# A change to a kernel

A Trainium2 kernel in Tile for eight cores. Each change is traced through the code before it is run; then its result is given, and at the end why.

## The inputs

From the reference program:

~~~python
kernel_name = 'mk_perceiver_d1_seqx_r2_d1a2cd'
~~~

The reference program's inputs, by name, type and shape, before any split over the cores:

~~~text
x: bfloat16 [8, 128, 512]
ctx_1024: bfloat16 [8, 2048, 512]
L0_xattn_Wq: bfloat16 [512, 512]
L0_xattn_Wk: bfloat16 [512, 512]
L0_xattn_Wv: bfloat16 [512, 512]
L0_xattn_Wo: bfloat16 [512, 512]
L0_attn_key: bfloat16 [1024, 2, 512]
L0_attn_value: bfloat16 [1024, 2, 512]
L0_attn_in_w: bfloat16 [1536, 512]
L0_attn_in_b: bfloat16 [1536]
L0_attn_out_w: bfloat16 [512, 512]
L0_attn_out_b: bfloat16 [512]
L0_ffn_router_w: bfloat16 [8, 512]
L0_ffn_w1: bfloat16 [8, 512, 2048]
L0_ffn_w2: bfloat16 [8, 2048, 512]
~~~

## The kernel

This version passes the check below. Parts that the changes do not touch are left out, as marked.

~~~python
from concourse import mybir
import concourse.bass as bass
from concourse.masks import make_identity
from concourse.kernels.custom_comms.mesh import (
    tile_mesh_allgather_device,
    tile_mesh_einops_device,
)
G8 = [list(range(8))]
BF = mybir.dt.bfloat16
F32 = mybir.dt.float32
F16 = mybir.dt.float16
I32 = mybir.dt.int32
U32 = mybir.dt.uint32
AF = mybir.ActivationFunctionType
OP = mybir.AluOpType
AX = mybir.AxisListType
CORES = ("core_a", "core_b", "hbm")
RND = 1536.0
EPS = 1e-5
CAP = 321
ISQ = 1.0 / (32.0 ** 0.5)
SLOTS = [(0, 128), (128, 128), (256, 65)]
def input_shard_spec():
    return {
        "x": (CORES, None, None),
        "ctx_1024": (CORES, None, None),
        "L0_ffn_w1": (CORES, None, None),
        "L0_ffn_w2": (CORES, None, None),
    }
PIECES = [(0, 256), (256, 256)]
def layer_norm(nc, sb, x, out, cst, tag, parts=1):
    w = 512 // parts
    st = sb.tile([128, parts, 6], F32, name="ln_st_" + tag)
    mv = sb.tile([128, 2], F32, name="ln_mv_" + tag)
    lv = sb.tile([128, 1], F32, name="ln_lv_" + tag)
    rs = sb.tile([128, 1], F32, name="ln_rs_" + tag)
    for i in range(parts):
        nc.vector.bn_stats(st[:, i, :], x[:, i * w : (i + 1) * w])
    nc.vector.bn_aggr(mv[:], st[:])
    nc.scalar.activation(lv[:], mv[:, 1:2], AF.Ln, bias=cst["eps"][:])
    nc.scalar.activation(rs[:], lv[:], AF.Exp, scale=-0.5)
    nc.vector.tensor_scalar(out=out, in0=x, scalar1=mv[:, 0:1], scalar2=rs[:], op0=OP.subtract, op1=OP.mult)
def all_max(tc, sb, ps, m, cols, cst, tag, warm=None):
    nc = tc.nc
    n, k = m.shape[1], len(cols)
    ag = sb.tile([128, 8, n], F32, name="gm_ag_" + tag)
    tile_mesh_allgather_device(tc, ag[:], m[:], "R p f -> S p R f", replica_groups=G8)
    mr = sb.tile([128, k], F32, name="gm_mr_" + tag)
    dg = sb.tile([128, k, 128], F32, name="gm_dg_" + tag)
    pb = ps.tile([128, k, 128], F32, name="gm_pb_" + tag, tag="tiny", bufs=1)
    for i, (a, b) in enumerate(cols):
        nc.vector.tensor_reduce(out=mr[:, i : i + 1], in_=ag[:, :, a:b], op=OP.max, axis=AX.XY)
    for i in range(k):
        nc.vector.tensor_scalar(out=dg[:, i, :], in0=cst["identf"][:], scalar1=mr[:, i : i + 1], scalar2=None, op0=OP.mult)
        nc.tensor.matmul(pb[:, i, :], lhsT=cst["ones128"][:], rhs=dg[:, i, :], start=True, stop=True)
    return pb
def keep_warm(nc, ps_tile, cst, n):
    for _ in range(n):
        nc.tensor.matmul(ps_tile, lhsT=cst["warm"][:, 0:128], rhs=cst["warm"][:, 0:128], start=True, stop=True, skip_group_check=True)
def constants(nc, cp):
    c = {}
    nc.scalar.preload_act_table_set("natural_log_exp_and_others")
    c["warm"] = cp.tile([128, 512], BF, name="warm")
    nc.vector.memset(c["warm"][:], 0.0)
    c["identf"] = cp.tile([128, 128], F32, name="identf")
    make_identity(nc, c["identf"][:])
    c["eps"] = cp.tile([128, 1], F32, name="eps")
    nc.vector.memset(c["eps"][:], EPS)
    c["rnd"] = cp.tile([128, 1], F32, name="rnd")
    nc.vector.memset(c["rnd"][:], RND)
    c["ones32"] = cp.tile([128, 32], BF, name="ones32")
    nc.vector.memset(c["ones32"][:], 1.0)
    c["ones1"] = cp.tile([1, 128], BF, name="ones1")
    nc.vector.memset(c["ones1"][:], 1.0)
    c["one8"] = cp.tile([128, 8], F32, name="one8")
    nc.vector.memset(c["one8"][:], 1.0)
    c["ident"] = cp.tile([128, 128], BF, name="ident")
    nc.vector.tensor_copy(c["ident"][:], c["identf"][:])
    c["ones128"] = cp.tile([128, 128], F32, name="ones128")
    nc.gpsimd.memset(c["ones128"][:], 1.0)
    c["mask_i"] = cp.tile([128, 128], I32, name="mask_i")
    nc.gpsimd.iota(c["mask_i"][:], pattern=[[-1, 128]], base=128, channel_multiplier=1)
    c["keyrow"] = cp.tile([128, 128], F32, name="keyrow")
    nc.gpsimd.iota(c["keyrow"][:], pattern=[[4, 4], [16, 8], [1, 4]], base=0, channel_multiplier=0, allow_small_or_imprecise_dtypes=True)
    c["slot"] = cp.tile([128, CAP], BF, name="slotiota")
    nc.gpsimd.iota(c["slot"][:], pattern=[[1, CAP]], base=-160, channel_multiplier=0, allow_small_or_imprecise_dtypes=True)
    c["iota8"] = cp.tile([128, 8], F32, name="iota8")
    nc.gpsimd.iota(c["iota8"][:], pattern=[[1, 8]], base=0, channel_multiplier=0, allow_small_or_imprecise_dtypes=True)
    return c
def late_constants(nc, cp, c):
    mi = c["mask_i"]
    nc.vector.tensor_single_scalar(out=mi[:], in_=mi[:], scalar=3, op=OP.bitwise_and)
    mf = cp.tile([128, 128], F32, name="mask_f")
    nc.vector.tensor_copy(mf[:], mi[:])
    c["mk"] = cp.tile([128, 128], BF, name="mk")
    c["mq"] = cp.tile([128, 128], BF, name="mq")
    nc.vector.memset(c["mk"][:], 0.0)
    nc.vector.memset(c["mq"][:], 0.0)
    nc.vector.tensor_scalar(out=c["mk"][0:4, :], in0=mf[0:4, :], scalar1=0.0, scalar2=None, op0=OP.is_equal)
    nc.vector.tensor_scalar(out=c["mq"][0:4, :], in0=mf[0:4, :], scalar1=0.0, scalar2=1e30, op0=OP.is_equal, op1=OP.mult)
    nc.vector.memset(c["mk"][32:33, :], 1.0)
    nc.vector.memset(c["mq"][32:33, :], -1e30)
    kr = c["keyrow"]
    kd = cp.tile([128, 128], F32, name="keydiag")
    nc.vector.tensor_mul(kd[:], kr[:], c["identf"][:])
    kc = cp.tile([128, 1], F32, name="keycol")
    nc.vector.reduce_sum(kc[:], kd[:], axis=AX.X)
    c["before"] = cp.tile([128, 128], BF, name="before")
    nc.vector.tensor_scalar(out=c["before"][:], in0=kr[:], scalar1=kc[:], scalar2=None, op0=OP.is_gt)
def load_my_weights(nc, ins, t, sb, pid):
    t["wn"] = sb.tile([128, 2, 512], BF, name="wn")
    in_w, out_w = ins["L0_attn_in_w"], ins["L0_attn_out_w"]
    nc.sync.dma_start(out=t["wn"][:, 0, :], in_=in_w[bass.ds(pid * 128, 128), :])
    nc.sync.dma_start(out=t["wn"][0:64, 1, :], in_=in_w[bass.ds(pid * 64 + 1024, 64), :])
    nc.sync.dma_start(out=t["wn"][64:128, 1, :], in_=out_w[bass.ds(pid * 64, 64), :])
def load_inputs(tc, ins, kp, sb, pid):
    nc = tc.nc
    t = {}
    def plain(name, shape, src, pool, eng=nc.sync):
        t[name] = pool.tile(shape, BF, name=name)
        eng.dma_start(out=t[name][:], in_=src)
    def trans(name, src, rows, parts, pool):
        t[name] = pool.tile([128, 4, rows], BF, name=name)
        n = rows // parts
        for i in range(parts):
            nc.sync.dma_start_transpose(out=t[name][:, :, i * n : (i + 1) * n], in_=src[i * n : (i + 1) * n, :])
    ctx = ins["ctx_1024"][0]
    plain("x", [128, 512], ins["x"][0], kp, nc.scalar)
    trans("WkT0", ins["L0_xattn_Wk"][0:256, :], 256, 1, sb)
    trans("ctxT0", ctx[0:256, :], 256, 1, sb)
    trans("WkT1", ins["L0_xattn_Wk"][256:512, :], 256, 1, sb)
    trans("ctxT1", ctx[256:512, :], 256, 1, sb)
    trans("WvT", ins["L0_xattn_Wv"][:, :], 512, 1, sb)
    trans("WqT", ins["L0_xattn_Wq"][:, :], 512, 1, sb)
    for c in range(2, 8):
        trans("ctxT%d" % c, ctx[256 * c : 256 * c + 256, :], 256, 1, sb)
        if c == 3:
            load_my_weights(nc, ins, t, sb, pid)
    trans("WoT", ins["L0_xattn_Wo"][:, :], 512, 1, sb)
    plain("rw", [8, 512], ins["L0_ffn_router_w"][:, :], kp)
    plain("ib", [1, 1536], ins["L0_attn_in_b"][:].unsqueeze(0), kp)
    plain("ob", [1, 512], ins["L0_attn_out_b"][:].unsqueeze(0), kp)
    t["w1"] = kp.tile([128, 4, 2048], BF, name="w1")
    t["w2"] = kp.tile([128, 16, 512], BF, name="w2")
    t["w1_src"] = ins["L0_ffn_w1"][0].rearrange("(k p) f -> p k f", p=128)
    t["w2_src"] = ins["L0_ffn_w2"][0].rearrange("(k p) f -> p k f", p=128)
    return t
def cross_attention(tc, t, kp, cp, sb, ps, cst, x1):
    nc = tc.nc
    W = Weights(tc, t, kp, sb, ps, cst)
    KT = [sb.tile([128, 4, 256], BF, name="KT%d" % c) for c in range(8)]
    V = [sb.tile([128, 512], BF, name="V%d" % i) for i in range(16)]
    QT = sb.tile([128, 4, 128], BF, name="QT")
    O = ps.tile([128, 4, 128], F32, name="O")
    den = ps.tile([128, 512], F32, name="den")
    PT, A = {}, {}
    rwT = kp.tile([128, 4, 8], BF, name="rwT")
    xn = sb.tile([128, 512], BF, name="xn")
    layer_norm(nc, sb, t["x"][:], xn[:], cst, "a")
    def k_group(c, gs):
        p = ps.tile([128, 512], F32, name="pk", tag="pj", bufs=2)
        for i, g in enumerate(gs):
            for e in range(4):
                nc.tensor.matmul(p[:, i * 256 : (i + 1) * 256], lhsT=t["WkT%d" % (g // 2)][:, e, g % 2 * 128 : g % 2 * 128 + 128], rhs=t["ctxT%d" % c][:, e, :], start=(e == 0), stop=(e == 3))
        nc.vector.tensor_copy(KT[c][:, gs[0] : gs[-1] + 1, :], p[:, 0 : 256 * len(gs)].rearrange("p (g k) -> p g k", g=len(gs)))
    def v_group(i):
        p = ps.tile([128, 512], F32, name="pv", tag="pj", bufs=2)
        o = (i % 2) * 128
        for e in range(4):
            nc.tensor.matmul(p[:], lhsT=t["ctxT%d" % (i // 2)][:, e, o : o + 128], rhs=t["WvT"][:, e, :], start=(e == 0), stop=(e == 3))
        nc.vector.tensor_copy(V[i][:], p[:])
    def scores(i):
        S = ps.tile([128, 4, 512], F32, name="S")
        o = (i % 2) * 128
        for g in range(4):
            for j in range(4):
                r = slice(32 * j, 32 * j + 32)
                nc.tensor.matmul(S[:, j, g * 128 : (g + 1) * 128], lhsT=KT[i // 2][r, g, o : o + 128], rhs=QT[r, g, :], start=True, stop=True)
        P = sb.tile([128, 4, 512], BF, name="P", bufs=6)
        nc.scalar.activation(P[:], S[:], AF.Exp, scale=ISQ)
        PT[i] = P
        if i % 2 and i < 12:
            A[i // 2] = sb.tile([128, 4, 512], BF, name="A", bufs=3)
            nc.gpsimd.tensor_tensor(out=A[i // 2][:], in0=PT[i - 1][:], in1=P[:], op=OP.add)
    def row_sum(src, first, last):
        for j in range(4):
            nc.tensor.matmul(den[32 * j : 32 * j + 32, :], lhsT=cst["ones32"][:], rhs=src[:, j, :], start=first, stop=last, skip_group_check=True)
    def av(i):
        P = PT[i]
        for g in range(4):
            for j in range(4):
                h = g * 4 + j
                nc.tensor.matmul(O[32 * j : 32 * j + 32, g, :], lhsT=V[i][:, 32 * h : 32 * h + 32], rhs=P[:, j, g * 128 : (g + 1) * 128],
                                 start=(i == 0 and g == 0), stop=(i == 15), skip_group_check=True)
        if i >= 12:
            row_sum(P, False, i == 15)
        if i % 2 and 5 <= i:
            p = (i - 5) // 2
            row_sum(A[p], p == 0, False)
    if True:
        wp = ps.tile([128, 512], F32, name="wp", tag="pj", bufs=2)
        for i in range(10):
            nc.tensor.matmul(wp[:], lhsT=cst["warm"][:, 0:128], rhs=cst["warm"][:], start=True, stop=True)
        k_group(0, (0, 1))
        k_group(0, (2, 3))
        pt = ps.tile([128, 4, 128], BF, name="pt_a", tag="pj", bufs=2)
        for e in range(4):
            nc.tensor.transpose(pt[:, e, :], xn[:, e * 128 : (e + 1) * 128], cst["ident"][:])
        xnT = sb.tile([128, 4, 128], BF, name="xnT")
        nc.vector.tensor_copy(xnT[:], pt[:])
        k_group(1, (0, 1))
        k_group(1, (2, 3))
        v_group(0)
        pq = ps.tile([128, 4, 128], F32, name="pq", tag="pj", bufs=2)
        for g in range(4):
            for e in range(4):
                nc.tensor.matmul(pq[:, g, :], lhsT=t["WqT"][:, e, g * 128 : (g + 1) * 128], rhs=xnT[:, e, :], start=(e == 0), stop=(e == 3))
        nc.vector.tensor_copy(QT[:], pq[:])
        v_group(1)
        work = [("k", c, (g,)) for c in range(2, 8) for g in range(4)]
        order = work[:2]
        for n in range(14):
            order += [("v", n + 2, None)] + work[2 * n + 2 : 2 * n + 4]
        cost = {"k": 1, "v": 2}
        total = sum(cost[k[0]] for k in order[:-1])
        done, adone, vdone, spent = 0, 0, 2, 0
        for i in range(16):
            if i == 3:
                W.max_send()
            scores(i)
            while i < 15 and adone < min(i, vdone - (1 if i < 14 else 0)):
                av(adone)
                adone += 1
            while done < len(order) and (i == 15 or (done < len(order) - 1 and spent < (i + 1) * total / 15)):
                kind, n, gs = order[done]
                if kind == "k":
                    k_group(n, gs)
                else:
                    v_group(n)
                    vdone += 1
                spent += cost[kind]
                done += 1
            if i == 1:
                late_constants(nc, cp, cst)
            if i == 7:
                W.max_spread()
            if i == 8:
                W.max_receive()
            if i == 8:
                prw = ps.tile([128, 4, 8], BF, name="prw", tag="pj", bufs=2)
                for e in range(4):
                    nc.tensor.transpose(prw[:, e, :], t["rw"][:, e * 128 : (e + 1) * 128], cst["ident"][0:8, 0:8])
                nc.vector.tensor_copy(rwT[:], prw[:])
            if i == 10:
                W.quantise()
                W.finish()
        while adone < 16:
            av(adone)
            adone += 1
        wp = ps.tile([128, 512], F32, name="wp", tag="pj", bufs=2)
        keep_warm(nc, wp[:, 0:128], cst, 30)
    lden = sb.tile([128, 512], F32, name="lden")
    rden = sb.tile([128, 512], F32, name="rden")
    nc.scalar.activation(lden[:], den[:], AF.Ln)
    nc.scalar.activation(rden[:], lden[:], AF.Exp, scale=-1.0)
    OT = sb.tile([128, 4, 128], BF, name="OT")
    nc.vector.tensor_tensor(out=OT[:], in0=O[:], in1=rden[:].rearrange("p (g q) -> p g q", g=4), op=OP.mult)
    po = ps.tile([128, 512], F32, name="po", tag="pj", bufs=2)
    for g in range(4):
        nc.tensor.matmul(po[:], lhsT=OT[:, g, :], rhs=t["WoT"][:, g, :], start=(g == 0), stop=(g == 3))
    keep_warm(nc, wp[:, 0:128], cst, 14)
    nc.vector.tensor_tensor(out=x1[:], in0=po[:], in1=t["x"][:], op=OP.add)
    return rwT, W
class Weights:
    def __init__(self, tc, t, kp, sb, ps, cst):
        self.tc, self.t, self.kp, self.sb, self.ps, self.cst = tc, t, kp, sb, ps, cst
        nc = tc.nc
        self.ws = kp.tile([128, 2], F32, name="ws")
        self.wi = kp.tile([128, 2], F32, name="wi")
        self.ws8 = kp.tile([128, 1], F32, name="ws8")
        self.wq = kp.tile([128, 8, 4, 256], BF, name="wq")
        self.brow = kp.tile([1, 1536], BF, name="brow")
    def max_send(self):
        nc, sb, t = self.tc.nc, self.sb, self.t
        wm = sb.tile([128, 2], F32, name="wm")
        for a in range(2):
            nc.vector.tensor_reduce(out=wm[:, a : a + 1], in_=t["wn"][:, a, :], op=OP.max, axis=AX.X, apply_absolute_value=True)
        ag = sb.tile([128, 8, 2], F32, name="wm_ag")
        last = ["WkT0", "WkT1", "WqT", "WvT", "WoT"] + ["ctxT%d" % c for c in range(8)]
        for k, name in enumerate(last):
            nc.gpsimd.tensor_copy(ag[:, k // 2, k % 2 : k % 2 + 1], t[name][:, 3, -1:])
        tile_mesh_allgather_device(self.tc, ag[:], wm[:], "R p f -> S p R f", replica_groups=G8)
        self.ag = ag
    def max_spread(self):
        nc, sb, ag, t = self.tc.nc, self.sb, self.ag, self.t
        mr = sb.tile([128, 2], F32, name="wm_mr")
        nc.vector.tensor_reduce(out=mr[:], in_=ag[:].rearrange("p r f -> p f r"), op=OP.max, axis=AX.X)
        dg = sb.tile([128, 2, 128], F32, name="wm_dg")
        for a in range(2):
            nc.vector.tensor_scalar(out=dg[:, a, :], in0=self.cst["identf"][:], scalar1=mr[:, a : a + 1], scalar2=None, op0=OP.mult)
        self.dg = dg
        for w in ("w1", "w2"):
            nc.vector.tensor_copy(t[w][:, 0, 0:2], mr[:])
            nc.sync.dma_start(out=t[w][:], in_=t[w + "_src"])
    def max_receive(self):
        nc, sb, dg = self.tc.nc, self.sb, self.dg
        pb = self.ps.tile([128, 256], F32, name="wm_pb", tag="pj", bufs=2)
        nc.tensor.matmul(pb[:], lhsT=self.cst["ones128"][:], rhs=dg[:].rearrange("p a q -> p (a q)"), start=True, stop=True)
        mx = sb.tile([128, 2], F32, name="wm_mx")
        nc.vector.tensor_reduce(out=mx[:, 0:1], in_=pb[:, 0:192], op=OP.max, axis=AX.X)
        nc.vector.tensor_reduce(out=mx[:, 1:2], in_=pb[:, 192:256], op=OP.max, axis=AX.X)
        nc.vector.tensor_scalar(out=self.ws[:], in0=mx[:], scalar1=1.0 / 127.0, scalar2=1e-8, op0=OP.mult, op1=OP.max)
        nc.vector.reciprocal(self.wi[:], self.ws[:])
        nc.vector.tensor_scalar(out=self.ws8[:], in0=self.ws[:, 0:1], scalar1=1e8, scalar2=None, op0=OP.mult)
    def quantise(self):
        nc, sb, t = self.tc.nc, self.sb, self.t
        pt = self.ps.tile([128, 4, 2, 128], BF, name="wq_pt", tag="pj", bufs=2)
        for a in range(2):
            for e in range(4):
                nc.tensor.transpose(pt[:, e, a, :], t["wn"][:, a, e * 128 : (e + 1) * 128], self.cst["ident"][:])
        h = sb.tile([128, 4, 256], F16, name="wq_h")
        pv = pt[:].rearrange("p e a i -> p e (a i)")
        for a, b, k in ((0, 192, 0), (192, 256, 1)):
            nc.vector.tensor_scalar(out=h[:, :, a:b], in0=pv[:, :, a:b], scalar1=self.wi[:, k : k + 1], scalar2=RND, op0=OP.mult, op1=OP.add)
        self.mine = sb.tile([128, 1024], BF, name="wq_mine")
        nc.vector.tensor_scalar(out=self.mine[:], in0=h[:].rearrange("p e i -> p (e i)"), scalar1=RND + 127.0, scalar2=RND, op0=OP.min, op1=OP.subtract)
        nc.gpsimd.tensor_scalar(out=self.brow[:], in0=t["ib"][:], scalar1=self.wi[0:1, 0:1], scalar2=None, op0=OP.mult)
    def finish(self):
        tile_mesh_allgather_device(self.tc, self.wq[:].rearrange("p r e i -> p r (e i)"), self.mine[:], "R p f -> S p R f", replica_groups=G8)
    def block(self, w, e, g):
        return self.wq[:, 4 * w + g, e, 0:128]
    def whole(self, w, e):
        return self.wq[:, :, e, 64 * w : 64 * w + 64]
def self_attention(tc, t, W, sb, ps, cst, y1, x2):
    nc = tc.nc
    ws, ws8, brow = W.ws, W.ws8, W.brow
    def tiny(name, dt=F32, n=1):
        return sb.tile([128, n], dt, name=name)
    wt = ps.tile([128, 4, 512], F32, name="wt", tag="SH")
    warm = lambda n: keep_warm(nc, wt[:, 0, 0:128], cst, n)
    m1 = tiny("m1", n=3)
    PX = [ps.tile([128, 512], F32, name="px%d" % w, tag="px%d" % w) for w in range(3)]
    warm(8)
    nc.tensor.matmul(PX[2][:], lhsT=cst["ones1"][:], rhs=brow[:, 1024:1536], start=True, stop=False)
    for w in range(2):
        for g in range(4):
            f0 = w * 512 + g * 128
            nc.tensor.matmul(PX[w][:, g * 128 : (g + 1) * 128], lhsT=brow[:, f0 : f0 + 128], rhs=cst["ones1"][:], start=(g == 0), stop=False, skip_group_check=True)
    warm(36)
    xn = sb.tile([128, 512], BF, name="xn2")
    layer_norm(nc, sb, y1[:], xn[:], cst, "b")
    pt = ps.tile([128, 4, 128], BF, name="pt_b", tag="tiny")
    for e in range(4):
        nc.tensor.transpose(pt[:, e, :], xn[:, e * 128 : (e + 1) * 128], cst["ident"][:])
    warm(6)
    xnT = sb.tile([128, 4, 128], BF, name="xnT2")
    nc.vector.tensor_copy(xnT[:], pt[:])
    for e in range(4):
        nc.tensor.matmul(PX[2][:], lhsT=xnT[:, e, :], rhs=W.whole(2, e), start=False, stop=(e == 3))
    nc.vector.tensor_reduce(out=m1[:, 2:3], in_=PX[2][:], op=OP.max, axis=AX.X, apply_absolute_value=True)
    for w in range(2):
        for g in range(4):
            for e in range(4):
                nc.tensor.matmul(PX[w][:, g * 128 : (g + 1) * 128], lhsT=W.block(w, e, g), rhs=xnT[:, e, :], start=False, stop=(e == 3), skip_group_check=True)
        nc.vector.tensor_reduce(out=m1[:, w : w + 1], in_=PX[w][:], op=OP.max, axis=AX.X, apply_absolute_value=True)
    warm(20)
    c1 = all_max(tc, sb, ps, m1, [(0, 3), (0, 1)], cst, "1")
    warm(36)
    g1, g1q = tiny("g1"), tiny("g1q")
    nc.vector.tensor_reduce(out=g1[:], in_=c1[:, 0, :], op=OP.max, axis=AX.X)
    rg = tiny("rg")
    nc.vector.reciprocal(rg[:], g1[:])
    sxa = tiny("sxa")
    nc.vector.tensor_scalar(out=sxa[:], in0=g1[:], scalar1=ws[:, 0:1], scalar2=1.0 / 127.0, op0=OP.mult, op1=OP.mult)
    r = tiny("r")
    nc.vector.tensor_scalar(out=r[:], in0=rg[:], scalar1=127.0, scalar2=ws8[:], op0=OP.mult, op1=OP.min)
    X16 = sb.tile([128, 3, 512], F16, name="X16")
    XI = sb.tile([128, 3, 512], BF, name="XI")
    nc.scalar.activation(X16[:, 0, :], PX[0][:], AF.Identity, bias=cst["rnd"][:], scale=r[:])
    nc.scalar.activation(X16[:, 1, :], PX[1][:], AF.Identity, bias=cst["rnd"][:], scale=r[:])
    nc.vector.tensor_reduce(out=g1q[:], in_=c1[:, 1, :], op=OP.max, axis=AX.X)
    sx = tiny("sx")
    nc.vector.tensor_scalar(out=sx[:], in0=sxa[:], scalar1=1e-8, scalar2=None, op0=OP.max)
    mq = tiny("mq", F16)
    nc.vector.tensor_scalar(out=mq[:], in0=g1q[:], scalar1=r[:], scalar2=RND, op0=OP.mult, op1=OP.add)
    sxq = tiny("sxq")
    nc.vector.tensor_scalar(out=sxq[:], in0=sx[:], scalar1=ISQ * 1e8, scalar2=None, op0=OP.mult)
# ... lines 388 to 400 left out
    q16 = sb.tile([128, 512], F16, name="q16")
    nc.vector.tensor_scalar(out=q16[:], in0=XI[:, 0, :], scalar1=rat[:], scalar2=RND, op0=OP.mult, op1=OP.add)
    nc.vector.tensor_scalar(out=XI[:, 1, :], in0=X16[:, 1, :], scalar1=RND + 127.0, scalar2=RND, op0=OP.min, op1=OP.subtract)
    QI = sb.tile([128, 512], BF, name="QI")
# ... lines 405 to 409 left out
    S = ps.tile([128, 4, 512], F32, name="S2", tag="SH")
# ... lines 411 to 419 left out
    SM = sb.tile([128, 16, 32], F32, name="SM")
    mxr = tiny("mxr", n=16)
    E = sb.tile([128, 16, 32], BF, name="E")
    sm = tiny("sm", n=16)
    rsm = tiny("rsm", n=16)
    Pn = sb.tile([128, 16, 32], BF, name="Pn")
    PTq = sb.tile([128, 512], BF, name="PTq")
# ... lines 427 to 435 left out
    def norm(hf, eng):
        eng.tensor_tensor(out=Pn[:, hh[hf], :], in0=E[:, hh[hf], :], in1=rsm[:, hh[hf]].unsqueeze(2).to_broadcast([128, 8, 32]), op=OP.mult)
    for hf in range(2):
        nc.vector.reduce_sum(sm[:, hh[hf]], E[:, hh[hf], :], axis=AX.X)
        nc.vector.reciprocal(rsm[:, hh[hf]], sm[:, hh[hf]])
    norm(0, nc.gpsimd)
    norm(1, nc.vector)
    for hf in range(2):
        nc.vector.transpose(PTq[:, 256 * hf : 256 * hf + 256], Pn[:, hh[hf], :].rearrange("p h k -> p (h k)"))
    H = ps.tile([128, 4, 512], F32, name="H2", tag="SH")
    for j in range(4):
        for g in range(4):
            for c in range(4):
                rr = slice(32 * c, 32 * c + 32)
                h = g * 4 + j
                o = (j * 4 + g) * 32
                nc.tensor.matmul(H[32 * j : 32 * j + 32, c, 32 * g : 32 * g + 32], lhsT=XI[rr, 2, 32 * h : 32 * h + 32], rhs=PTq[rr, o : o + 32], start=True, stop=True,
                                 tile_position=(32 * c, 32 * j), skip_group_check=True)
    Hv = H[:, :, 0:128]
    m2 = tiny("m2")
    nc.vector.tensor_reduce(out=m2[:], in_=Hv, op=OP.max, axis=AX.XY, apply_absolute_value=True)
    keep_warm(nc, PX[0][:, 0:128], cst, 18)
    c2 = all_max(tc, sb, ps, m2, [(0, 1)], cst, "2")
    keep_warm(nc, PX[0][:, 0:128], cst, 24)
    g2 = tiny("g2")
    nc.vector.tensor_reduce(out=g2[:], in_=c2[:, 0, :], op=OP.max, axis=AX.X)
    rg2 = tiny("rg2")
    nc.vector.reciprocal(rg2[:], g2[:])
    rh = tiny("rh")
    nc.vector.tensor_scalar(out=rh[:], in0=rg2[:], scalar1=127.0, scalar2=sx8[:], op0=OP.mult, op1=OP.min)
    h16 = sb.tile([128, 4, 4, 32], F16, name="h16")
    h16v, Hq = h16[:], Hv.rearrange("p c (g q) -> p c g q", g=4)
    nc.scalar.activation(h16v[:, 2:4], Hq[:, 2:4], AF.Identity, bias=cst["rnd"][:], scale=rh[:])
    nc.vector.tensor_scalar(out=h16v[:, 0:2], in0=Hq[:, 0:2], scalar1=rh[:], scalar2=RND, op0=OP.mult, op1=OP.add)
    HI = sb.tile([128, 4, 128], BF, name="HI")
    nc.vector.tensor_scalar(out=HI[:].rearrange("p g (c q) -> p g c q", c=4), in0=h16[:].rearrange("p c g q -> p g c q"), scalar1=RND + 127.0, scalar2=RND, op0=OP.min, op1=OP.subtract)
    sh = tiny("sh")
    nc.vector.tensor_scalar(out=sh[:], in0=g2[:], scalar1=sx[:], scalar2=1.0 / 127.0, op0=OP.mult, op1=OP.mult)
    so = tiny("so")
    nc.vector.tensor_scalar(out=so[:], in0=sh[:], scalar1=1e-8, scalar2=ws[:, 1:2], op0=OP.max, op1=OP.mult)
    rso = tiny("rso")
    nc.vector.reciprocal(rso[:], so[:])
    orow = sb.tile([1, 512], BF, name="orow")
    nc.vector.tensor_scalar(out=orow[:], in0=t["ob"][:], scalar1=rso[0:1, :], scalar2=None, op0=OP.mult)
    so8 = tiny("so8")
    nc.vector.tensor_scalar(out=so8[:], in0=so[:], scalar1=1e8, scalar2=None, op0=OP.mult)
    py = [ps.tile([128, 256], F32, name="py%d" % i, tag=("px0", "px2")[i]) for i in range(2)]
    m3 = tiny("m3", n=2)
    for i in range(2):
        cs = slice(4 * i, 4 * i + 4)
        for g in range(4):
            nc.tensor.matmul(py[i][:], lhsT=HI[:, g, :], rhs=W.whole(3, g)[:, cs, :], start=(g == 0), stop=False)
        nc.tensor.matmul(py[i][:], lhsT=cst["ones1"][:], rhs=orow[:, 256 * i : 256 * i + 256], start=False, stop=True)
        nc.vector.tensor_reduce(out=m3[:, i : i + 1], in_=py[i][:], op=OP.max, axis=AX.X, apply_absolute_value=True)
    keep_warm(nc, PX[1][:, 0:128], cst, 18)
    c3 = all_max(tc, sb, ps, m3, [(0, 2)], cst, "3")
    keep_warm(nc, PX[1][:, 0:128], cst, 60)
    g3 = tiny("g3")
    nc.vector.tensor_reduce(out=g3[:], in_=c3[:, 0, :], op=OP.max, axis=AX.X)
    rg3 = tiny("rg3")
    nc.vector.reciprocal(rg3[:], g3[:])
    ry = tiny("ry")
    nc.vector.tensor_scalar(out=ry[:], in0=rg3[:], scalar1=127.0, scalar2=so8[:], op0=OP.mult, op1=OP.min)
    sya = tiny("sya")
    nc.vector.tensor_scalar(out=sya[:], in0=g3[:], scalar1=so[:], scalar2=1.0 / 127.0, op0=OP.mult, op1=OP.mult)
    y16 = sb.tile([128, 512], F16, name="y16")
    YI = sb.tile([128, 512], BF, name="YI")
    a, b = slice(0, 256), slice(256, 512)
    nc.scalar.activation(y16[:, b], py[1][:], AF.Identity, bias=cst["rnd"][:], scale=ry[:])
    nc.vector.tensor_scalar(out=y16[:, a], in0=py[0][:], scalar1=ry[:], scalar2=RND, op0=OP.mult, op1=OP.add)
    sy = tiny("sy")
    nc.vector.tensor_scalar(out=sy[:], in0=sya[:], scalar1=1e-8, scalar2=None, op0=OP.max)
    for h in (a, b):
        nc.vector.tensor_scalar(out=YI[:, h], in0=y16[:, h], scalar1=RND + 127.0, scalar2=RND, op0=OP.min, op1=OP.subtract)
    for h in (a, b):
        nc.vector.scalar_tensor_tensor(out=x2[:, h], in0=YI[:, h], scalar=sy[:], in1=y1[:, h], op0=OP.mult, op1=OP.add)
def route(tc, sb, ps, cst, xf, rwT):
    nc = tc.nc
    pt = ps.tile([128, 4, 128], BF, name="pt_c", tag="m", bufs=4)
    for e in range(4):
        nc.tensor.transpose(pt[:, e, :], xf[:, e * 128 : (e + 1) * 128], cst["ident"][:])
    xfT = sb.tile([128, 4, 128], BF, name="xfT")
    nc.vector.tensor_copy(xfT[:], pt[:])
    pl = ps.tile([128, 8], F32, name="pl", tag="tiny", bufs=1)
    for e in range(4):
        nc.tensor.matmul(pl[:], lhsT=xfT[:, e, :], rhs=rwT[:, e, :], start=(e == 0), stop=(e == 3))
    top = sb.tile([128, 8], F32, name="top")
    nc.vector.max(top[:], pl[:])
    tix = sb.tile([128, 8], U32, name="tix")
    nc.vector.max_index(tix[:], top[:], pl[:])
    tif = sb.tile([128, 2], F32, name="tif")
    nc.vector.tensor_copy(tif[:], tix[:, 0:2])
    o0 = sb.tile([128, 8], F32, name="o0")
    nc.vector.tensor_scalar(out=o0[:], in0=cst["iota8"][:], scalar1=tif[:, 0:1], scalar2=None, op0=OP.is_equal)
    M = sb.tile([128, 8, 1], BF, name="M")
    nc.vector.scalar_tensor_tensor(out=M[:, :, 0], in0=cst["iota8"][:], scalar=tif[:, 1:2], in1=o0[:], op0=OP.is_equal, op1=OP.add)
    return M, (top, tif, o0)
def gates(nc, sb, cst, top, tif, o0):
    nl1 = sb.tile([128, 1], F32, name="nl1")
    nc.vector.tensor_scalar(out=nl1[:], in0=top[:, 0:1], scalar1=-1.0, scalar2=None, op0=OP.mult)
    e2 = sb.tile([128, 1], F32, name="e2")
    nc.scalar.activation(e2[:], top[:, 1:2], AF.Exp, bias=nl1[:])
    sw = sb.tile([128, 1], F32, name="sw")
    nc.scalar.activation(sw[:], e2[:], AF.Silu)
    o1 = sb.tile([128, 8], F32, name="o1")
    nc.vector.tensor_scalar(out=o1[:], in0=cst["iota8"][:], scalar1=tif[:, 1:2], scalar2=None, op0=OP.is_equal)
    dn = sb.tile([128, 1], F32, name="dn")
    nc.vector.tensor_scalar(out=dn[:], in0=e2[:], scalar1=1.0, scalar2=None, op0=OP.add)
    g0 = sb.tile([128, 1], F32, name="g0")
    nc.vector.reciprocal(g0[:], dn[:])
    o2 = sb.tile([128, 8], F32, name="o2")
    nc.vector.scalar_tensor_tensor(out=o2[:], in0=o1[:], scalar=e2[:], in1=o0[:], op0=OP.mult, op1=OP.add)
    G = sb.tile([128, 8], F32, name="G")
    nc.vector.tensor_scalar(out=G[:], in0=o2[:], scalar1=g0[:], scalar2=None, op0=OP.mult)
    return G
def experts(tc, t, sb, ps, cst, rwT, x2, outs):
    nc = tc.nc
    xf = sb.tile([128, 512], BF, name="xf")
    layer_norm(nc, sb, x2[:], xf[:], cst, "c", parts=2)
    XA = [sb.tile([128, 8, 256], BF, name="XA%d" % h) for h in range(2)]
    tile_mesh_allgather_device(tc, XA[0][:], xf[:, 0:256], "R p f -> S p R f", replica_groups=G8, stream="b")
    M, chosen = route(tc, sb, ps, cst, xf, rwT)
    wt = ps.tile([128, 128], F32, name="wt3", tag="dt", bufs=2)
    keep_warm(nc, wt[:], cst, 32)
    MR = sb.tile([128, 8, 1], BF, name="MR")
    tile_mesh_einops_device(tc, MR[:], M[:], rearrange="R p S f -> S p R f", replica_groups=G8)
    tile_mesh_allgather_device(tc, XA[1][:], xf[:, 256:512], "R p f -> S p R f", replica_groups=G8, stream="c")
    res = sb.tile([128, 512], F32, name="res")
    nc.gpsimd.tensor_tensor(out=res[:], in0=x2[:], in1=xf[:], op=OP.add)
    G = gates(nc, sb, cst, *chosen)
    pr = ps.tile([128, 1], F32, name="pr", tag="tiny", bufs=1)
    for r in range(8):
        nc.tensor.matmul(pr[:], lhsT=cst["before"][:], rhs=MR[:, r, :], start=(r == 0), stop=(r == 7))
    keep_warm(nc, wt[:], cst, 12)
    incl = sb.tile([128, 8], F32, name="incl")
    nc.vector.tensor_tensor_scan(incl[:], cst["one8"][:], MR[:, :, 0], 0.0, op0=OP.mult, op1=OP.add)
    off = sb.tile([128, 8], F32, name="off")
    nc.vector.tensor_scalar(out=off[:], in0=MR[:, :, 0], scalar1=-4097.0, scalar2=4096.0 - 160.0, op0=OP.mult, op1=OP.add)
    offi = sb.tile([128, 8], F32, name="offi")
    nc.vector.tensor_tensor(out=offi[:], in0=off[:], in1=incl[:], op=OP.add)
    sl = sb.tile([128, 8], F32, name="sl")
    nc.vector.tensor_scalar(out=sl[:], in0=offi[:], scalar1=pr[:], scalar2=None, op0=OP.add)
    D = [sb.tile([128, CAP], BF, name="D%d" % r) for r in range(8)]
    for r in range(8):
        nc.vector.tensor_scalar(out=D[r][:], in0=cst["slot"][:], scalar1=sl[:, r : r + 1], scalar2=None, op0=OP.is_equal)
    SO = sb.tile([128, 8], F32, name="SO")
    tile_mesh_einops_device(tc, SO[:].unsqueeze(2), sl[:].unsqueeze(2), rearrange="R p S f -> S p R f", replica_groups=G8)
    bufT = [sb.tile([128, CAP], BF, name="bufT%d" % e) for e in range(4)]
    pd = [ps.tile([128, CAP], F32, name="pd%d" % e, tag="m", bufs=4) for e in range(4)]
# ... lines 585 to 590 left out
    hT = [sb.tile([128, CAP], BF, name="hT%d" % f) for f in range(16)]
    Dg = [sb.tile([128, CAP], BF, name="Dg%d" % r) for r in range(8)]
    for r in range(8):
        nc.vector.tensor_scalar(out=Dg[r][:], in0=cst["slot"][:], scalar1=SO[:, r : r + 1], scalar2=G[:, r : r + 1], op0=OP.is_equal, op1=OP.mult)
    for f in range(16):
        ph = ps.tile([128, CAP], F32, name="ph", tag="m", bufs=4)
# ... lines 597 to 599 left out
    DT = sb.tile([128, 3, 1024], BF, name="DT")
    for s, (o, n) in enumerate(SLOTS):
        pdt = ps.tile([128, 1024], BF, name="pdt", tag="dt", bufs=2)
        for r in range(8):
            nc.tensor.transpose(pdt[0:n, r * 128 : (r + 1) * 128], Dg[r][:, o : o + n], cst["ident"][:])
        nc.vector.tensor_copy(DT[0:n, s, :], pdt[0:n, :])
    ov = outs[0].rearrange("l (c b r) d -> c l b r d", c=4, b=4)
    def combine(i, oa, ob, a, w):
        pc = ps.tile([128, w], F32, name="pc", tag="dt", bufs=2)
        for s, (o, n) in enumerate(SLOTS):
            for r in range(8):
                rhs = oa[:, r, s, :] if s < 2 else ob[:, r, :]
                nc.tensor.matmul(pc[:], lhsT=DT[0:n, s, r * 128 : (r + 1) * 128], rhs=rhs, start=(s == 0 and r == 0), stop=(s == 2 and r == 7))
        fin = sb.tile([128, w], BF, name="fin%d" % i)
        nc.vector.tensor_tensor(out=fin[:], in0=pc[:], in1=res[:, a : a + w], op=OP.add)
        FA = sb.tile([128, 8, w], BF, name="FA%d" % i)
        tile_mesh_allgather_device(tc, FA[:], fin[:], "R p f -> S p R f", replica_groups=G8, stream="bc"[i % 2])
        for c in range(4):
            eng = (nc.sync, nc.scalar)[c % 2]
            eng.dma_start(out=ov[c][:, :, :, a : a + w].rearrange("l b r d -> l (b r) d"), in_=FA[32 * c : 32 * c + 32, :, :])
    pend = []
    for i, (a, w) in enumerate(PIECES):
        og = sb.tile([128, 2, w], BF, name="og%d" % i)
        oh = sb.tile([65, w], BF, name="oh%d" % i)
        oa = sb.tile([128, 8, 2, w], BF, name="oa%d" % i)
        ob = sb.tile([65, 8, w], BF, name="ob%d" % i)
        for s, (o, n) in enumerate(SLOTS):
            p2 = ps.tile([128, w], F32, name="p2", tag="m", bufs=4)
            for f in range(16):
                nc.tensor.matmul(p2[0:n, :], lhsT=hT[f][:, o : o + n], rhs=t["w2"][:, f, a : a + w], start=(f == 0), stop=(f == 15))
            nc.vector.tensor_copy(og[:, s, :] if s < 2 else oh[:], p2[0:n, :])
            if s == 1:
                tile_mesh_allgather_device(tc, oa[:].rearrange("p r s f -> p r (s f)"), og[:].rearrange("p s f -> p (s f)"), "R p f -> S p R f", replica_groups=G8)
        tile_mesh_allgather_device(tc, ob[:], oh[:], "R p f -> S p R f", replica_groups=G8, stream="b")
        pend.append((i, oa, ob, a, w))
    for args in pend:
        combine(*args)
def kernel(tc, ins, outs):
    nc = tc.nc
    pid = nc.sync.partition_id()
    ET = mybir.EngineType
    by_hand = lambda: tc.manual_schedule(engines={ET.PE, ET.DVE, ET.Activation, ET.Pool})
    with tc.sbuf_pool(name="const", bufs=1) as cp, tc.sbuf_pool(name="keep", bufs=1) as kp:
        with by_hand():
            cst = constants(nc, cp)
        x1 = kp.tile([128, 512], BF, name="x1")
        with tc.sbuf_pool(name="s1", bufs=1) as sb:
            t = load_inputs(tc, ins, kp, sb, pid)
            with tc.psum_pool(name="ps1", bufs=1) as ps, by_hand():
                rwT, W = cross_attention(tc, t, kp, cp, sb, ps, cst, x1)
        with tc.sbuf_pool(name="s2", bufs=1, reuse_waits="tile") as sb:
            y1 = sb.tile([128, 512], BF, name="y1")
            tile_mesh_einops_device(tc, y1[:], x1[:], rearrange="R (c b S) f -> S (c R b) f", sizes={"c": 4, "b": 4}, replica_groups=G8)
            x2 = sb.tile([128, 512], F32, name="x2")
            with tc.psum_pool(name="ps2", bufs=1, reuse_waits="tile") as ps:
                with by_hand():
                    self_attention(tc, t, W, sb, ps, cst, y1, x2)
            with tc.psum_pool(name="ps3", bufs=1, reuse_waits="tile") as ps:
                with tc.manual_schedule(engines={ET.PE, ET.Pool}):
                    experts(tc, t, sb, ps, cst, rwT, x2, outs)
~~~

## The check

Each version is built for the chip and then run in the instruction-level simulator with its race detector on. The run must end, and the outputs must be finite and agree with the reference within bounds. A version can fail by a data race, a semaphore race, a deadlock, NaN or inf, wrong values, a read of memory that it has not written, or a refusal by the build. The simulator fills memory that was never written with NaN and refuses most reads of bytes that still belong to an earlier tile. Tile gives a tile its slot at its first write; tiles of one tag take their slots in the order in which the code first writes them, while other ready work may be reordered; a deadlock over slots is found when the kernel is built.

## Change 1, to the kernel above

~~~diff
--- before.py
+++ after.py
@@ -17,6 +17,7 @@
 CORES = ("core_a", "core_b", "hbm")
 RND = 1536.0
 EPS = 1e-5
+SUM_MAX = 2.0**40
 CAP = 321
 ISQ = 1.0 / (32.0 ** 0.5)
 SLOTS = [(0, 128), (128, 128), (256, 65)]
@@ -53,7 +54,7 @@
     for i in range(k):
         nc.vector.tensor_scalar(out=dg[:, i, :], in0=cst["identf"][:], scalar1=mr[:, i : i + 1], scalar2=None, op0=OP.mult)
         nc.tensor.matmul(pb[:, i, :], lhsT=cst["ones128"][:], rhs=dg[:, i, :], start=True, stop=True)
-    return pb
+    return pb, ag
 def keep_warm(nc, ps_tile, cst, n):
     for _ in range(n):
         nc.tensor.matmul(ps_tile, lhsT=cst["warm"][:, 0:128], rhs=cst["warm"][:, 0:128], start=True, stop=True, skip_group_check=True)
@@ -145,14 +146,13 @@
     t["w1_src"] = ins["L0_ffn_w1"][0].rearrange("(k p) f -> p k f", p=128)
     t["w2_src"] = ins["L0_ffn_w2"][0].rearrange("(k p) f -> p k f", p=128)
     return t
-def cross_attention(tc, t, kp, cp, sb, ps, cst, x1):
+def cross_attention(tc, t, kp, cp, sb, ps, cst, x1, ext, safe):
     nc = tc.nc
     W = Weights(tc, t, kp, sb, ps, cst)
     KT = [sb.tile([128, 4, 256], BF, name="KT%d" % c) for c in range(8)]
     V = [sb.tile([128, 512], BF, name="V%d" % i) for i in range(16)]
     QT = sb.tile([128, 4, 128], BF, name="QT")
     O = ps.tile([128, 4, 128], F32, name="O")
-    den = ps.tile([128, 512], F32, name="den")
     PT, A = {}, {}
     rwT = kp.tile([128, 4, 8], BF, name="rwT")
     xn = sb.tile([128, 512], BF, name="xn")
@@ -170,7 +170,7 @@
             nc.tensor.matmul(p[:], lhsT=t["ctxT%d" % (i // 2)][:, e, o : o + 128], rhs=t["WvT"][:, e, :], start=(e == 0), stop=(e == 3))
         nc.vector.tensor_copy(V[i][:], p[:])
     def scores(i):
-        S = ps.tile([128, 4, 512], F32, name="S")
+        S = ps.tile([128, 4, 512], F32, name="S", tag="S")
         o = (i % 2) * 128
         for g in range(4):
             for j in range(4):
@@ -180,8 +180,13 @@
         nc.scalar.activation(P[:], S[:], AF.Exp, scale=ISQ)
         PT[i] = P
         if i % 2 and i < 12:
-            A[i // 2] = sb.tile([128, 4, 512], BF, name="A", bufs=3)
+            A[i // 2] = sb.tile([128, 4, 512], BF, name="A", tag="A", bufs=3)
             nc.gpsimd.tensor_tensor(out=A[i // 2][:], in0=PT[i - 1][:], in1=P[:], op=OP.add)
+    def router():
+        prw = ps.tile([128, 4, 8], BF, name="prw", tag="pj", bufs=2)
+        for e in range(4):
+            nc.tensor.transpose(prw[:, e, :], t["rw"][:, e * 128 : (e + 1) * 128], cst["ident"][0:8, 0:8])
+        nc.vector.tensor_copy(rwT[:], prw[:])
     def row_sum(src, first, last):
         for j in range(4):
             nc.tensor.matmul(den[32 * j : 32 * j + 32, :], lhsT=cst["ones32"][:], rhs=src[:, j, :], start=first, stop=last, skip_group_check=True)
@@ -197,26 +202,32 @@
         if i % 2 and 5 <= i:
             p = (i - 5) // 2
             row_sum(A[p], p == 0, False)
-    if True:
-        wp = ps.tile([128, 512], F32, name="wp", tag="pj", bufs=2)
-        for i in range(10):
-            nc.tensor.matmul(wp[:], lhsT=cst["warm"][:, 0:128], rhs=cst["warm"][:], start=True, stop=True)
-        k_group(0, (0, 1))
-        k_group(0, (2, 3))
-        pt = ps.tile([128, 4, 128], BF, name="pt_a", tag="pj", bufs=2)
+    wp = ps.tile([128, 512], F32, name="wp", tag="pj", bufs=2)
+    for i in range(10):
+        nc.tensor.matmul(wp[:], lhsT=cst["warm"][:, 0:128], rhs=cst["warm"][:], start=True, stop=True)
+    k_group(0, (0, 1))
+    k_group(0, (2, 3))
+    pt = ps.tile([128, 4, 128], BF, name="pt_a", tag="pj", bufs=2)
+    for e in range(4):
+        nc.tensor.transpose(pt[:, e, :], xn[:, e * 128 : (e + 1) * 128], cst["ident"][:])
+    xnT = sb.tile([128, 4, 128], BF, name="xnT")
+    nc.vector.tensor_copy(xnT[:], pt[:])
+    k_group(1, (0, 1))
+    k_group(1, (2, 3))
+    v_group(0)
+    pq = ps.tile([128, 4, 128], F32, name="pq", tag="pj", bufs=2)
+    for g in range(4):
         for e in range(4):
-            nc.tensor.transpose(pt[:, e, :], xn[:, e * 128 : (e + 1) * 128], cst["ident"][:])
-        xnT = sb.tile([128, 4, 128], BF, name="xnT")
-        nc.vector.tensor_copy(xnT[:], pt[:])
-        k_group(1, (0, 1))
-        k_group(1, (2, 3))
-        v_group(0)
-        pq = ps.tile([128, 4, 128], F32, name="pq", tag="pj", bufs=2)
-        for g in range(4):
-            for e in range(4):
-                nc.tensor.matmul(pq[:, g, :], lhsT=t["WqT"][:, e, g * 128 : (g + 1) * 128], rhs=xnT[:, e, :], start=(e == 0), stop=(e == 3))
-        nc.vector.tensor_copy(QT[:], pq[:])
-        v_group(1)
+            nc.tensor.matmul(pq[:, g, :], lhsT=t["WqT"][:, e, g * 128 : (g + 1) * 128], rhs=xnT[:, e, :], start=(e == 0), stop=(e == 3))
+    nc.vector.tensor_copy(QT[:], pq[:])
+    v_group(1)
+    OT = sb.tile([128, 4, 128], BF, name="OT")
+    if safe:
+        exact_attention(nc, t, sb, ps, cst, KT, V, QT, O, k_group, v_group, W, lambda: late_constants(nc, cp, cst), router)
+        nc.vector.tensor_copy(OT[:], O[:])
+        nc.vector.memset(ext[:], 1.0)
+    else:
+        den = ps.tile([128, 512], F32, name="den")
         work = [("k", c, (g,)) for c in range(2, 8) for g in range(4)]
         order = work[:2]
         for n in range(14):
@@ -247,10 +258,7 @@
             if i == 8:
                 W.max_receive()
             if i == 8:
-                prw = ps.tile([128, 4, 8], BF, name="prw", tag="pj", bufs=2)
-                for e in range(4):
-                    nc.tensor.transpose(prw[:, e, :], t["rw"][:, e * 128 : (e + 1) * 128], cst["ident"][0:8, 0:8])
-                nc.vector.tensor_copy(rwT[:], prw[:])
+                    router()
             if i == 10:
                 W.quantise()
                 W.finish()
@@ -259,18 +267,59 @@
             adone += 1
         wp = ps.tile([128, 512], F32, name="wp", tag="pj", bufs=2)
         keep_warm(nc, wp[:, 0:128], cst, 30)
-    lden = sb.tile([128, 512], F32, name="lden")
-    rden = sb.tile([128, 512], F32, name="rden")
-    nc.scalar.activation(lden[:], den[:], AF.Ln)
-    nc.scalar.activation(rden[:], lden[:], AF.Exp, scale=-1.0)
-    OT = sb.tile([128, 4, 128], BF, name="OT")
-    nc.vector.tensor_tensor(out=OT[:], in0=O[:], in1=rden[:].rearrange("p (g q) -> p g q", g=4), op=OP.mult)
+        lden = sb.tile([128, 512], F32, name="lden")
+        rden = sb.tile([128, 512], F32, name="rden")
+        nc.scalar.activation(lden[:], den[:], AF.Ln)
+        nc.scalar.activation(rden[:], lden[:], AF.Exp, scale=-1.0)
+        nc.vector.tensor_tensor(out=OT[:], in0=O[:], in1=rden[:].rearrange("p (g q) -> p g q", g=4), op=OP.mult)
     po = ps.tile([128, 512], F32, name="po", tag="pj", bufs=2)
     for g in range(4):
         nc.tensor.matmul(po[:], lhsT=OT[:, g, :], rhs=t["WoT"][:, g, :], start=(g == 0), stop=(g == 3))
-    keep_warm(nc, wp[:, 0:128], cst, 14)
+    if not safe:
+        keep_warm(nc, wp[:, 0:128], cst, 14)
     nc.vector.tensor_tensor(out=x1[:], in0=po[:], in1=t["x"][:], op=OP.add)
+    if not safe:
+        nc.vector.tensor_reduce(out=ext[:, 0:1], in_=den[:], op=OP.max, axis=AX.X)
+        nc.vector.tensor_reduce(out=ext[:, 1:2], in_=den[:], op=OP.min, axis=AX.X)
     return rwT, W
+def exact_attention(nc, t, sb, ps, cst, KT, V, QT, O, k_group, v_group, W, late, router):
+    late()
+    for c in range(2, 8):
+        k_group(c, (0, 1))
+        k_group(c, (2, 3))
+    for i in range(2, 16):
+        v_group(i)
+    router()
+    W.max_send()
+    W.max_spread()
+    W.max_receive()
+    W.quantise()
+    W.finish()
+    for g in range(4):
+        for j in range(4):
+            h, r = 4 * g + j, slice(32 * j, 32 * j + 32)
+            S = ps.tile([128, 4, 512], F32, name="S_rows", tag="S")
+            for c in range(8):
+                nc.tensor.matmul(S[:, c // 2, c % 2 * 256 : c % 2 * 256 + 256], lhsT=QT[r, g, :], rhs=KT[c][r, g, :], start=(c % 2 == 0), stop=True, skip_group_check=True)
+            mx = sb.tile([128, 1], F32, name="row_max", bufs=2)
+            nc.vector.tensor_reduce(out=mx[:], in_=S[:], op=OP.max, axis=AX.XY)
+            nm = sb.tile([128, 1], F32, name="row_nmax", bufs=2)
+            nc.vector.tensor_scalar(out=nm[:], in0=mx[:], scalar1=-ISQ, scalar2=None, op0=OP.mult)
+            P = sb.tile([128, 4, 512], BF, name="P", bufs=6)
+            dn = sb.tile([128, 1], F32, name="row_den", bufs=2)
+            nc.scalar.activation(P[:], S[:], AF.Exp, bias=nm[:], scale=ISQ, accum_out=dn[:])
+            rd = sb.tile([128, 1], F32, name="row_rden", bufs=2)
+            nc.vector.reciprocal(rd[:], dn[:])
+            Pn = sb.tile([128, 4, 512], BF, name="P_rows", tag="A", bufs=3)
+            nc.vector.tensor_scalar(out=Pn[:], in0=P[:], scalar1=rd[:], scalar2=None, op0=OP.mult)
+            PT = sb.tile([128, 16, 128], BF, name="PT_rows", bufs=2)
+            for a in range(4):
+                pt = ps.tile([128, 4, 128], BF, name="pt_rows", tag="pj", bufs=2)
+                for b in range(4):
+                    nc.tensor.transpose(pt[:, b, :], Pn[:, a, b * 128 : (b + 1) * 128], cst["ident"][:])
+                nc.vector.tensor_copy(PT[:, 4 * a : 4 * a + 4, :], pt[:])
+            for i in range(16):
+                nc.tensor.matmul(O[32 * j : 32 * j + 32, g, :], lhsT=V[i][:, 32 * h : 32 * h + 32], rhs=PT[:, i, :], start=(i == 0 and g == 0), stop=(i == 15), skip_group_check=True)
 class Weights:
     def __init__(self, tc, t, kp, sb, ps, cst):
         self.tc, self.t, self.kp, self.sb, self.ps, self.cst = tc, t, kp, sb, ps, cst
@@ -331,14 +380,14 @@
         return self.wq[:, 4 * w + g, e, 0:128]
     def whole(self, w, e):
         return self.wq[:, :, e, 64 * w : 64 * w + 64]
-def self_attention(tc, t, W, sb, ps, cst, y1, x2):
+def self_attention(tc, t, W, sb, ps, cst, y1, x2, ext, flag):
     nc = tc.nc
     ws, ws8, brow = W.ws, W.ws8, W.brow
     def tiny(name, dt=F32, n=1):
         return sb.tile([128, n], dt, name=name)
     wt = ps.tile([128, 4, 512], F32, name="wt", tag="SH")
     warm = lambda n: keep_warm(nc, wt[:, 0, 0:128], cst, n)
-    m1 = tiny("m1", n=3)
+    m1 = tiny("m1", n=4)
     PX = [ps.tile([128, 512], F32, name="px%d" % w, tag="px%d" % w) for w in range(3)]
     warm(8)
     nc.tensor.matmul(PX[2][:], lhsT=cst["ones1"][:], rhs=brow[:, 1024:1536], start=True, stop=False)
@@ -355,6 +404,10 @@
     warm(6)
     xnT = sb.tile([128, 4, 128], BF, name="xnT2")
     nc.vector.tensor_copy(xnT[:], pt[:])
+    nc.vector.reciprocal(ext[:, 1:2], ext[:, 1:2])
+    good = tiny("good")
+    nc.vector.tensor_scalar(out=good[:], in0=ext[:, 0:1], scalar1=ext[:, 1:2], scalar2=SUM_MAX, op0=OP.max, op1=OP.is_le)
+    nc.vector.tensor_scalar(out=m1[:, 3:4], in0=good[:], scalar1=-1.0, scalar2=1.0, op0=OP.mult, op1=OP.add)
     for e in range(4):
         nc.tensor.matmul(PX[2][:], lhsT=xnT[:, e, :], rhs=W.whole(2, e), start=False, stop=(e == 3))
     nc.vector.tensor_reduce(out=m1[:, 2:3], in_=PX[2][:], op=OP.max, axis=AX.X, apply_absolute_value=True)
@@ -364,7 +417,7 @@
                 nc.tensor.matmul(PX[w][:, g * 128 : (g + 1) * 128], lhsT=W.block(w, e, g), rhs=xnT[:, e, :], start=False, stop=(e == 3), skip_group_check=True)
         nc.vector.tensor_reduce(out=m1[:, w : w + 1], in_=PX[w][:], op=OP.max, axis=AX.X, apply_absolute_value=True)
     warm(20)
-    c1 = all_max(tc, sb, ps, m1, [(0, 3), (0, 1)], cst, "1")
+    c1, ag1 = all_max(tc, sb, ps, m1, [(0, 3), (0, 1)], cst, "1")
     warm(36)
     g1, g1q = tiny("g1"), tiny("g1q")
     nc.vector.tensor_reduce(out=g1[:], in_=c1[:, 0, :], op=OP.max, axis=AX.X)
@@ -452,13 +505,19 @@
                 nc.tensor.matmul(H[32 * j : 32 * j + 32, c, 32 * g : 32 * g + 32], lhsT=XI[rr, 2, 32 * h : 32 * h + 32], rhs=PTq[rr, o : o + 32], start=True, stop=True,
                                  tile_position=(32 * c, 32 * j), skip_group_check=True)
     Hv = H[:, :, 0:128]
+    if flag is not None:
+        fl = tiny("fl")
+        nc.vector.tensor_reduce(out=fl[:], in_=ag1[:, :, 3:4], op=OP.max, axis=AX.XY)
     m2 = tiny("m2")
     nc.vector.tensor_reduce(out=m2[:], in_=Hv, op=OP.max, axis=AX.XY, apply_absolute_value=True)
     keep_warm(nc, PX[0][:, 0:128], cst, 18)
-    c2 = all_max(tc, sb, ps, m2, [(0, 1)], cst, "2")
+    c2, _ = all_max(tc, sb, ps, m2, [(0, 1)], cst, "2")
     keep_warm(nc, PX[0][:, 0:128], cst, 24)
     g2 = tiny("g2")
     nc.vector.tensor_reduce(out=g2[:], in_=c2[:, 0, :], op=OP.max, axis=AX.X)
+    if flag is not None:
+        bad = ps.tile([1, 1], F32, name="bad", tag="tiny")
+        nc.tensor.matmul(bad[:], lhsT=fl[:], rhs=cst["one8"][:, 0:1], start=True, stop=True)
     rg2 = tiny("rg2")
     nc.vector.reciprocal(rg2[:], g2[:])
     rh = tiny("rh")
@@ -479,6 +538,8 @@
     nc.vector.tensor_scalar(out=orow[:], in0=t["ob"][:], scalar1=rso[0:1, :], scalar2=None, op0=OP.mult)
     so8 = tiny("so8")
     nc.vector.tensor_scalar(out=so8[:], in0=so[:], scalar1=1e8, scalar2=None, op0=OP.mult)
+    if flag is not None:
+        nc.vector.tensor_copy(flag[:], bad[:])
     py = [ps.tile([128, 256], F32, name="py%d" % i, tag=("px0", "px2")[i]) for i in range(2)]
     m3 = tiny("m3", n=2)
     for i in range(2):
@@ -488,7 +549,7 @@
         nc.tensor.matmul(py[i][:], lhsT=cst["ones1"][:], rhs=orow[:, 256 * i : 256 * i + 256], start=False, stop=True)
         nc.vector.tensor_reduce(out=m3[:, i : i + 1], in_=py[i][:], op=OP.max, axis=AX.X, apply_absolute_value=True)
     keep_warm(nc, PX[1][:, 0:128], cst, 18)
-    c3 = all_max(tc, sb, ps, m3, [(0, 2)], cst, "3")
+    c3, _ = all_max(tc, sb, ps, m3, [(0, 2)], cst, "3")
     keep_warm(nc, PX[1][:, 0:128], cst, 60)
     g3 = tiny("g3")
     nc.vector.tensor_reduce(out=g3[:], in_=c3[:, 0, :], op=OP.max, axis=AX.X)
@@ -634,7 +695,7 @@
         pend.append((i, oa, ob, a, w))
     for args in pend:
         combine(*args)
-def kernel(tc, ins, outs):
+def run(tc, ins, outs, flag):
     nc = tc.nc
     pid = nc.sync.partition_id()
     ET = mybir.EngineType
@@ -643,17 +704,26 @@
         with by_hand():
             cst = constants(nc, cp)
         x1 = kp.tile([128, 512], BF, name="x1")
+        ext = kp.tile([128, 2], F32, name="ext")
         with tc.sbuf_pool(name="s1", bufs=1) as sb:
             t = load_inputs(tc, ins, kp, sb, pid)
-            with tc.psum_pool(name="ps1", bufs=1) as ps, by_hand():
-                rwT, W = cross_attention(tc, t, kp, cp, sb, ps, cst, x1)
+            with tc.psum_pool(name="ps1", bufs=1, reuse_waits="tile") as ps, by_hand():
+                rwT, W = cross_attention(tc, t, kp, cp, sb, ps, cst, x1, ext, flag is None)
         with tc.sbuf_pool(name="s2", bufs=1, reuse_waits="tile") as sb:
             y1 = sb.tile([128, 512], BF, name="y1")
             tile_mesh_einops_device(tc, y1[:], x1[:], rearrange="R (c b S) f -> S (c R b) f", sizes={"c": 4, "b": 4}, replica_groups=G8)
             x2 = sb.tile([128, 512], F32, name="x2")
             with tc.psum_pool(name="ps2", bufs=1, reuse_waits="tile") as ps:
                 with by_hand():
-                    self_attention(tc, t, W, sb, ps, cst, y1, x2)
+                    self_attention(tc, t, W, sb, ps, cst, y1, x2, ext, flag)
             with tc.psum_pool(name="ps3", bufs=1, reuse_waits="tile") as ps:
                 with tc.manual_schedule(engines={ET.PE, ET.Pool}):
                     experts(tc, t, sb, ps, cst, rwT, x2, outs)
+def kernel(tc, ins, outs):
+    nc = tc.nc
+    with tc.sbuf_pool(name="guard", bufs=1) as gp:
+        flag = gp.tile([1, 1], I32, name="flag")
+        run(tc, ins, outs, flag)
+        redo = nc.values_load(flag[0:1, 0:1], min_val=0, max_val=128)
+    with tc.If(redo > 0):
+        run(tc, ins, outs, None)
~~~

### Trace

1. Hunks in order.
   - `SUM_MAX` added.
   - `all_max` returns `pb, ag`.
   - `cross_attention` takes `ext, safe`. `den` moves into the else branch, and S and A get explicit tags.
   - `router()` wraps the prw block (tag `pj`).
   - The prologue is dedented, and OT is created earlier.
   - The tail writes `ext` from `den`.
   - `exact_attention` is new (tags S, P, A, pj; new row_* and PT_rows tiles).
   - `m1` grows from 3 to 4 columns. `good`, `fl` and `bad` (PSUM tag `tiny`) are new, and `flag` is written.
   - `kernel` becomes `run`, called once plainly and once under `tc.If(redo > 0)`. ps1 gets `reuse_waits="tile"`.

2. `all_max` callers: `c1, ag1 =`, `c2, _ =` and `c3, _ =` cover all three calls. With n = 4, `ag` is [128, 8, 4]. The range `(0, 3)` still covers columns 0 to 2 and `(0, 1)` column 0, so column 3 does not enter the scale. Is column 3 written before the send? `nc.vector.tensor_scalar(out=m1[:, 3:4], ...)` stands before the three PX reductions, and the gather follows them all. Written.

3. PSUM of ps1 in the first run. O takes 1 bank, S 2048 fp32 per partition = 8 KiB = 4 banks, `pj` 2 and den 1: eight. In the safe run den is absent: seven. The `S_rows` tile shares tag S with bufs 1, so it adds nothing. Both fit.

4. Is `den` bound where it is read? `row_sum` is a closure over the function's `den`; it is called only from `av`, which runs only in the else branch after the assignment. The later `ext` reductions stand under `if not safe`. Bound in both cases. `wp` is assigned before the branch and used after it only when not safe.

5. Is all of `den` written before `tensor_reduce(out=ext[:, 0:1], in_=den[:], ...)`? `row_sum` loops j = 0..3 over partitions 32j to 32j+31 and 512 columns. The first call is at i = 5 with p = 0 and start True. Then i = 7, 9, 11, 13, 15 add A[1] to A[5], and i = 12..15 add P directly, with stop at i = 15. At i = 15 the P sum with stop precedes A[5]'s accumulation, as in the old code; the matmul without start still adds, because `last_mm` has no observed effect by the Trainium skill's PSUM page. The reads come after `adone < 16` is exhausted, on a tracked tile. `lden` on ScalarE and the reductions on VectorE touch the same bank. Can they collide? OT needs rden, which needs lden, and the reductions sit behind OT and x1 on VectorE; VectorE's OT multiply waits for rden. ScalarE has therefore finished reading den. The last 14 `keep_warm` matmuls target a `pj` bank, not den's.

6. ps2 reuses banks that `ext` now reads late. The new reads are accessors of den, so den's release depends on them, and the tile that takes its bank in ps2 waits. The first `warm(8)` may start later. VectorE's ext reads wait on nothing in ps2, so no cycle forms.

7. Arithmetic of the guard. `reciprocal(ext[:, 1:2])` gives 1/min. `max(ext0, 1/min) <= 2**40` yields 1.0, and then `-1 * 1 + 1 = 0`. den is a sum of 2048 positive exponentials; moderate scores give about 2e3, far below 1.1e12. The scalar pointer and immediate are legal on VectorE. In-place reciprocal on one element per partition is an identical overlap and safe. The same-engine chain through `[P,1]` scalars needs semaphores, which are generated from tile accesses.

8. `fl`: `ag1[:, :, 3:4]` is [128, 8, 1] reduced over XY to [128, 1]. All eight ranks' slices arrive with the gather, which the c1 reductions already waited for. On every core the same eight values are reduced, so the flag agrees across cores.

9. `bad`: lhsT `fl` [128, 1], rhs `one8[:, 0:1]` [128, 1], both F32; output [1, 1] fp32. Tag `tiny`, one slot. The order of first writes is pt_b, gm_pb_1, gm_pb_2, bad, gm_pb_3. Could the slot deadlock? `bad` needs gm_pb_2 released; its last reader is the `g2` reduce, earlier on VectorE than anything waiting for `bad`. gm_pb_3 needs `bad` released by `tensor_copy(flag[:], bad[:])`, which precedes py and m3 on VectorE. TensorE reaches `bad` after 24 warm matmuls that wait on PX[0], not on the flag. The chain is acyclic. Banks: SH 4, px 3, tiny 1 = 8, unchanged.

10. `flag` is I32 in SBUF, read from PSUM as fp32: VectorE may read PSUM in any dtype, and the narrow-write rule does not concern an SBUF output. The value is exactly 0, within `min_val=0, max_val=128`. `values_load` follows the copy inside the guard pool, so the bytes are written.

11. The exact path is built even if never taken. Key order: c goes to S[:, c//2, c%2*256], so a = 1, b = 2 is key 768 = V[6], and PT index 4*1+2 = 6. The matmul at odd c has start False; even c cleared that bank, so the second half overwrites. O uses start only at g = 0, i = 0 in each quadrant; g = 1 columns find clear bits and overwrite. Rows r differ by j, yet S has one slot, so a new j waits until the earlier S was read. Slots: `pt_rows` alternates two `pj` slots, each freed by its VectorE copy before a third use. P, Pn and PT_rows are consumed within their own trip. No slot cycle is seen.

12. Does the safe run see its inputs written? `max_send` through `finish` keep their order; `max_receive` follows `max_spread`, which sets `dg`. `router()` fills rwT. `ext` is filled by memset with 1.0, so `good` is 1. With `flag=None` the fl, bad and copy blocks drop out together.

13. SBUF in s1: roughly 115 KiB there, 58 in keep, 6 in const, about 179 in all. The safe branch adds 8 KiB of PT_rows and drops 4 KiB of lden and rden. That is far from 208 KiB.

14. The second `run` under `tc.If`. Its instructions form one discrete unit. Its pools reuse addresses after the first run's pools close, with releases depending on accessors. Its mesh exchanges are skipped by every core alike, because step 8 makes the flag common, so no peer waits for a missing arrival. Whether the mesh helper and manual schedules build inside a conditional is not shown; the Trainium skill does not say. That remains the main doubt, together with the semaphores a doubled kernel needs. No printed line contradicts it.

15. Left-out parts of self_attention and experts are not touched by the hunks, and no changed name is reused differently there as far as the printed lines show.

16. Weighing: no fault was found on the executed path. The riskiest new access is the `bad` tile in the one-slot `tiny` tag, closed by the `g2` reduce before it and the flag copy after it. The conditional body with collectives carries the remaining risk, as a build refusal or a semaphore complaint. The forecast is a pass.

Verdict before the run: it passes the check (chance of passing: 66 in 100).

### Result

The version passed the check.

## Why change 1 passed

A near version deadlocked:

~~~text
concourse.bass_interp.DeadlockException: Deadlock detected!
Tile bad_1768 (needed by I-1826, InstMatmult from kernel.py::518) is waiting for a slot of tag 'px1' of pool 'ps2' (bufs=1); all of that tag's slots are held by px1_1326.
If the tiles on a line above must be live at the same time, raise bufs= for their tag or give some of them another tag.
Core 0, ins I-1848, InstTensorCopy from kernel.py::542 deadlocked waiting for instruction I-1826, InstMatmult from kernel.py::518 to complete in instruction I-1848
Core 0, ins I-1852, InstMatmult from kernel.py::548 deadlocked waiting for instruction I-1826, InstMatmult from kernel.py::518 to start in instruction I-1852
[cut]
~~~

From that version to this one:

~~~diff
--- before.py
+++ after.py
@@ -509,5 +509,4 @@
         fl = tiny("fl")
         nc.vector.tensor_reduce(out=fl[:], in_=ag1[:, :, 3:4], op=OP.max, axis=AX.XY)
-        bad = ps.tile([1, 1], F32, name="bad", tag="px1")
     m2 = tiny("m2")
     nc.vector.tensor_reduce(out=m2[:], in_=Hv, op=OP.max, axis=AX.XY, apply_absolute_value=True)
@@ -515,8 +514,9 @@
     c2, _ = all_max(tc, sb, ps, m2, [(0, 1)], cst, "2")
     keep_warm(nc, PX[0][:, 0:128], cst, 24)
-    if flag is not None:
-        nc.tensor.matmul(bad[:], lhsT=fl[:], rhs=cst["one8"][:, 0:1], start=True, stop=True)
     g2 = tiny("g2")
     nc.vector.tensor_reduce(out=g2[:], in_=c2[:, 0, :], op=OP.max, axis=AX.X)
+    if flag is not None:
+        bad = ps.tile([1, 1], F32, name="bad", tag="tiny")
+        nc.tensor.matmul(bad[:], lhsT=fl[:], rhs=cst["one8"][:, 0:1], start=True, stop=True)
     rg2 = tiny("rg2")
     nc.vector.reciprocal(rg2[:], g2[:])
~~~

The place where the near version broke is the PSUM slot of `bad` in ps2, where all eight banks are taken: SH 4, px0 to px2 three, `tiny` one. So `bad` must borrow a slot whose tile is finished.

The near version put it in `px1` with its matmul after the 24 warm matmuls. The message says that slot was held by `px1_1326`. PX[1] is still written later by `keep_warm(nc, PX[1][:, 0:128], cst, 18)` and by the 60 after `c3`. TensorE is in the hand-scheduled set, so those stand behind the `bad` matmul in its order, while the slot cannot be released until they run. I-1848, at line 542 (counted on from the second hunk's line 515) the copy `nc.vector.tensor_copy(flag[:], bad[:])`, waits for I-1826 to complete. I-1852, at line 548 the first `py` matmul statement, behind it on TensorE, waits for it to start.

The passing version uses `tag="tiny"`. That slot holds the second `gm_pb`, whose last printed reader is the `g2` reduce, now in front of the `bad` matmul. The flag copy, ahead of the `m3` reductions on VectorE, then frees the slot for the third `all_max`. The rule, from the message: a one-slot tag gives no slot while an earlier tile still has accesses to come.

On a chip. No chip run of this version is shown, and a pass in the simulator leaves that open.

The trace in hindsight. The forecast was right. Step 9 decided it: it ordered the `tiny` tiles as pt_b, gm_pb_1, gm_pb_2, bad, gm_pb_3 and closed both ends with the `g2` reduce and the flag copy. 

Recounted and correct: eight banks in ps1 and in ps2, key 768 as V[6], 115 KiB in s1.

Step 14 rested on a guess about collectives inside the conditional; the result settles that it builds and passes the check. Whether the `If` arm ever executed is not shown. Step 9 assumed that no left-out line takes the `tiny` tag.

To carry over. When a new PSUM tile borrows a one-slot tag under a hand-ordered engine, look for any later access to the tile already in that slot, warm-up matmuls included, and check that its last one comes before the newcomer's first write.
